# A change to a kernel

A Trainium2 kernel in raw Bass. Each change is traced through the code before it is run; then its result is given, and at the end why.

## The inputs

From the reference program:

~~~python
kernel_name = 'mk_xattn_ffn_d1_seqx_r2_a7e938'
~~~

The reference program's inputs, by name, type and shape:

~~~text
x: float32 [8, 1024, 512]
ctx_1024: float32 [8, 64, 512]
L0_xattn_Wq: float32 [512, 512]
L0_xattn_bq: float32 [512]
L0_xattn_Wk: float32 [512, 512]
L0_xattn_bk: float32 [512]
L0_xattn_Wv: float32 [512, 512]
L0_xattn_bv: float32 [512]
L0_xattn_Wo: float32 [512, 512]
L0_xattn_bo: float32 [512]
L0_ffn_w_freq_real: float32 [512, 512]
L0_ffn_w_freq_imag: float32 [512, 512]
L0_ffn_bias: float32 [512]
~~~

## The kernel

This version passes the check below.

~~~python
from contextlib import ExitStack
import numpy as np
import concourse.bass as bass
from concourse import mybir
F32 = mybir.dt.float32
F32R = mybir.dt.float32r
F16 = mybir.dt.float16
I32 = mybir.dt.int32
ALU = mybir.AluOpType
ACT = mybir.ActivationFunctionType
AX = mybir.AxisListType
RMAX = bass.bass_isa.ReduceOp.max
P = 128
EPS = 1e-5
HIGH, LOW = 0, 1
PASSES = ((HIGH, HIGH), (HIGH, LOW), (LOW, HIGH))
EXPONENT_BITS = 0x7F800000
LN_GAIN = 10
TOP = 13
P_GAIN = 14
STAT1, NORM1, PAIR = -5, -4, -2
VALUES, PROJECT, FORWARD, RESULT = 1, 2, 3, 4
def tables(D):
    a = 2 * (P * np.arange(D // 2 // P)[None, None, :, None] + np.arange(P)[:, None, None, None]) \
        + np.arange(2)[None, :, None, None]
    angle = 2 * np.pi * ((a * np.arange(D // 2)) % D) / D
    return np.stack([np.cos(angle), np.sin(angle)], axis=1).astype(np.float32)
def xattn_ffn_kernel(nc, x, ctx, Wq, bq, Wk, bk, Wv, bv, Wo, bo, w_real, w_imag, bias, cos_sin, identity, out):
    B, S, D = x.shape
    KEYS = ctx.shape[1]
    HEADS = 16
    HD = D // HEADS
    C = D // P
    HALF = D // 2
    PAIRS = HEADS // 2
    HPC = P // HD
    TPB = S // P
    TILES = B * TPB
    TG = 4
    VW = 2 * HD + 2
    SCALE = 1.0 / float(np.sqrt(np.float32(HD)))
    assert TPB == 8 and C == 4 and KEYS * 2 == P and B * KEYS == D and B > 2
    x_groups = x.rearrange("b (g p t) f -> (b g) p t f", p=P, t=TG)
    out_groups = out.rearrange("b (g p t) f -> (b g) p t f", p=P, t=TG)
    stack = ExitStack()
    with stack:
        def sb(name, shape, dt, where=stack):
            return where.enter_context(nc.sbuf_tensor(name, shape, dt))
        def ps(name, shape):
            return stack.enter_context(nc.psum_tensor(name, shape, F32))
        def sem(name):
            return stack.enter_context(nc.semaphore(name))
        key_blocks = sb("key_blocks", [P, 2, B, C, HPC * KEYS], F16)
        value_blocks = sb("value_blocks", [P, 2, B, PAIRS, VW], F16)
        WqT = sb("WqT", [P, 2, C, C, P], F16)
        WoT = sb("WoT", [P, 2, C, C, P], F16)
        ffn = sb("ffn", [P, 2, C, D], F16)
        bo_rows = sb("bo_rows", [P, D], F32)
        bias_rows = sb("bias_rows", [P, D], F32)
        ident = sb("ident", [P, P], F32)
        bias_cols = sb("bias_cols", [P, 3, C], F32)
        peaks = sb("peaks", [P, 3, 8], F32)
        powers = sb("powers", [P, 8], F32)
        gains = sb("gains", [P, 3, 8], F32)
        factors = sb("factors", [P, 4], F32)
        minus_half = sb("minus_half", [P, 1], F32)
        wide = sb("wide", [P, C, D], F32)
        early = ExitStack()
        turned = sb("turned", [P, 2, 2, C, D], F32R, early)
        spectra = turned
        trig = sb("trig", [P, 3, 2, 2, 2, HALF], F32R, early)
        odd = sb("odd", [P, 2, HALF], F32, early)
        sums = sb("sums", [P, 2, D], F32, early)
        columns = sb("columns", [P, 2, 2, 2, 2, 2, P], F32R, early)
        raw = sb("raw", [P, 3, C, D], F32, early)
        keys = sb("keys", [P, C, D], F32, early)
        parts = sb("parts", [P, 2, C, D], F16, early)
        bv_rows = sb("bv_rows", [P, D], F32, early)
        early.close()
        q_sum = sb("q_sum", [P, 2, 2, 2 * P], F32)
        q = sb("q", [P, 2, 2, C, 2 * P], F16)
        shifted = sb("shifted", [P, HEADS, KEYS], F32)
        prob = sb("prob", [P, HEADS * KEYS], F32)
        prob_parts = sb("prob_parts", [P, 2, 2, HEADS * KEYS], F16)
        probT = sb("probT", [P, 2, 2, PAIRS, P], F16)
        o_rows = sb("o_rows", [P, 2, D], F32)
        o_parts = sb("o_parts", [P, 2, 2, D], F16)
        oT = sb("oT", [P, 2, 2, C, P], F16)
        n2 = sb("n2", [P, 2, D], F32)
        n2_parts = sb("n2_parts", [P, 2, 2, D], F16)
        n2T = sb("n2T", [P, 2, 2, C, P], F16)
        most = sb("most", [P, 2, HEADS], F32)
        per_sum = sb("per_sum", [P, 2, HEADS], F32)
        stats = sb("stats", [P, 2, 2, 6], F32)
        moments = sb("moments", [P, 2, 4, 2], F32)
        vareps = sb("vareps", [P, 2, 4], F32)
        rstd = sb("rstd", [P, 2, 4], F32)
        rows = sb("rows", [P, 4, TG, D], F32)
        n1 = sb("n1", [P, 2, D], F32)
        n1_parts = sb("n1_parts", [P, 2, 2, 2, D], F16)
        n1T = sb("n1T", [P, 2, 2, 2, C, P], F16)
        ps_q = ps("ps_q", [P, 2, 2 * P])
        ps_proj = ps("ps_proj", [P, D])
        ps_ffn = ps("ps_ffn", [P, D])
        ps_spare = ps("ps_spare", [P, D])
        ps_s = ps("ps_s", [P, 2, D])
        ps_o = ps("ps_o", [P, PAIRS, P])
        banks = [ps_q[:].rearrange("p a b -> p (a b)"),
                 ps_proj[:], ps_ffn[:], ps_spare[:], ps_s[:, 0, :], ps_s[:, 1, :],
                 ps_o[:, 0:4, :].rearrange("p a b -> p (a b)"), ps_o[:, 4:8, :].rearrange("p a b -> p (a b)")]
        ctx_in, wk_in, wv_in, trig_in, ident_in = map(sem, ("ctx_in", "wk_in", "wv_in", "trig_in", "ident_in"))
        real_in, imag_in, wq_in, wo_in = map(sem, ("real_in", "imag_in", "wq_in", "wo_in"))
        cols_in, bv_in, rows_in = map(sem, ("cols_in", "bv_in", "rows_in"))
        turn_made, key_made, value_made, g_made, a_made = map(sem, ("turn_made", "key_made", "value_made", "g_made", "a_made"))
        turn_hi, turn_lo, key_kept, value_kept = map(sem, ("turn_hi", "turn_lo", "key_kept", "value_kept"))
        trig_hi, trig_lo, trig_neg, cols_hi, cols_lo = map(sem, ("trig_hi", "trig_lo", "trig_neg", "cols_hi", "cols_lo"))
        g_odd, g_sum, g_hi, g_lo, a_odd, a_sum = map(sem, ("g_odd", "g_sum", "g_hi", "g_lo", "a_odd", "a_sum"))
        peak_own, peak_all, gain_ready, chain = map(sem, ("peak_own", "peak_all", "gain_ready", "chain"))
        bound_ready, query_ready = map(sem, ("bound_ready", "query_ready"))
        part_hi, part_lo, weight_turned, keys_spread, values_spread = map(
            sem, ("part_hi", "part_lo", "weight_turned", "keys_spread", "values_spread"))
        filled, ones_set, ffn_hi, ffn_lo = map(sem, ("filled", "ones_set", "ffn_hi", "ffn_lo"))
        bn1, mv1, ve1, rs1, n1_made, n1_hi, n1_lo = map(sem, ("bn1", "mv1", "ve1", "rs1", "n1_made", "n1_hi", "n1_lo"))
        q_made, q_kept, q_hi, q_lo = map(sem, ("q_made", "q_kept", "q_hi", "q_lo"))
        s_made, s_max, s_shifted, p_made, p_hi, p_lo = map(
            sem, ("s_made", "s_max", "s_shifted", "p_made", "p_hi", "p_lo"))
        o_made, o_rec, o_kept, o_hi, o_lo = map(sem, ("o_made", "o_rec", "o_kept", "o_hi", "o_lo"))
        proj_made, xb_made, x2_made, bn2, mv2, ve2, rs2 = map(
            sem, ("proj_made", "xb_made", "x2_made", "bn2", "mv2", "ve2", "rs2"))
        n2_made, n2_hi, n2_lo, ffn_made, x2b_made, y_made = map(
            sem, ("n2_made", "n2_hi", "n2_lo", "ffn_made", "x2b_made", "y_made"))
        x_in, y_out, n1_turned, p_turned, o_turned, n2_turned = (
            [sem(f"{name}_{turn}") for turn in range(2)]
            for name in ("x_in", "y_out", "n1_turned", "p_turned", "o_turned", "n2_turned"))
        def due(eng, *waits, alone=False):
            waits = [(semaphore, value) for semaphore, value in waits if not isinstance(value, int) or value > 0]
            if alone and any(not isinstance(value, int) for _, value in waits):
                waits = [(semaphore, value if isinstance(value, int) else eng.to_reg(value)) for semaphore, value in waits]
                eng.wait_ge(waits[0][0], 1)
            for semaphore, value in waits:
                eng.wait_ge(semaphore, value)
        def steps(eng, step, first=STAT1 - 2):
            for k in range(first, TPB):
                step(0, k)
            with eng.Fori(1, B - 1) as b:
                for k in range(TPB):
                    step(b, k)
            for k in range(TPB * (B - 1), TILES + RESULT):
                step(0, k)
        def on(b, k):
            return not isinstance(b, int) or 0 <= k < TILES
        def at(b, k):
            return b * TPB + k
        def row_tile(b, k):
            group = k // TG
            return rows[:, ((b + group // 2) % 2) * 2 + group % 2, k % TG, :]
        PQ, PB, PK, PV, PO, PA, PBIAS = range(7)
        SCORES, PROJ, FFN, QUERY = range(4)
        block = stack.enter_context(nc.Block())
        def rounds(b, t, each=TPB):
            return b * (each // 2) + t // 2
        @block.sync
        def _(sp):
            weight_rows = "(r p) f -> p r f"
            spectrum_rows = "(c p a) o -> a p c o"
            sp.dma_start(raw[:, 0], ctx.rearrange("b k f -> (b k) f").rearrange(weight_rows, p=P)).then_inc(ctx_in, 16)
            sp.dma_start(ident[:], identity).then_inc(ident_in, 16)
            sp.dma_start(raw[:, 1], Wk.rearrange(weight_rows, p=P)).then_inc(wk_in, 16)
            with nc.allow_non_contiguous_dma(reason="two biases as columns, 4 KB"):
                sp.dma_start(bias_cols[:, 0, :], bq.rearrange("(c p) -> p c", p=P)).then_inc(cols_in, 16)
                sp.dma_start(bias_cols[:, 1, :], bk.rearrange("(c p) -> p c", p=P)).then_inc(cols_in, 16)
            sp.dma_start(wide[:].rearrange("p r n -> p (r n)"), cos_sin).then_inc(trig_in, 16)
            sp.dma_start(raw[:, 2], Wv.rearrange(weight_rows, p=P)).then_inc(wv_in, 16)
            sp.dma_start(bv_rows[:], bv.partition_broadcast(P)).then_inc(bv_in, 16)
            sp.dma_start(bo_rows[:], bo.partition_broadcast(P)).then_inc(rows_in, 16)
            sp.dma_start(bias_rows[:], bias.partition_broadcast(P)).then_inc(rows_in, 16)
            sp.wait_ge(turn_made, C)
            for a in range(2):
                sp.dma_start(raw[:, 0, 2 * a:2 * a + 2, :], w_real.rearrange(spectrum_rows, p=P, a=2)[a]).then_inc(real_in, 16)
            sp.wait_ge(turn_made, 2 * C)
            for a in range(2):
                sp.dma_start(raw[:, 1, 2 * a:2 * a + 2, :], w_imag.rearrange(spectrum_rows, p=P, a=2)[a]).then_inc(imag_in, 16)
            sp.wait_ge(turn_made, 3 * C)
            sp.dma_start(raw[:, 2], Wq.rearrange(weight_rows, p=P)).then_inc(wq_in, 16)
            for n, turned_weight in enumerate((WqT, WoT)):
                sp.wait_ge(part_lo, 3 + n)
                if n == 0:
                    sp.dma_start(raw[:, 2], Wo.rearrange(weight_rows, p=P)).then_inc(wo_in, 16)
                sp.dma_start_transpose(turned_weight[:].rearrange("p a r c o -> p (a r c) o"),
                                       parts[:].rearrange("p a r f -> p (a r f)")).then_inc(weight_turned, 16)
            sp.wait_ge(g_made, 2 * C)
            sp.wait_ge(weight_turned, 32)
            sp.wait_ge(g_hi, 2 * C)
            sp.wait_ge(g_lo, 2 * C)
            def step(b, k):
                if on(b, k - FORWARD):
                    t = k - FORWARD
                    due(sp, (n2_lo, at(b, t) + 1),
                            (ffn_made, at(b, t) - 1), alone=True)
                    sp.dma_start_transpose(n2T[:, t % 2].rearrange("p a c n -> p (a c) n"),
                                           n2_parts[:, t % 2].rearrange("p a f -> p (a f)")).then_inc(n2_turned[t % 2], 16)
                if (k - RESULT) % TG == TG - 1 and on(b, k - RESULT):
                    t = k - RESULT
                    due(sp, (y_made, at(b, t) + 1), alone=True)
                    group = t // TG
                    sp.dma_start(out_groups[b * (TPB // TG) + group],
                                 rows[:, ((b + group // 2) % 2) * 2 + group % 2]).then_inc(y_out[group % 2], 16)
                if (k - STAT1 + 2) % TG == 0 and on(b, k - STAT1 + 2):
                    group = (k - STAT1 + 2) // TG
                    due(sp, (y_out[group % 2], rounds(b, group - 4, TPB // TG) * 16 + 16), alone=True)
                    sp.dma_start(rows[:, ((b + group // 2) % 2) * 2 + group % 2],
                                 x_groups[b * (TPB // TG) + group]).then_inc(x_in[group % 2], 16)
                if (k - NORM1) % 2 == 1 and on(b, k - NORM1):
                    t = k - NORM1
                    ring = (t // 2) % 2
                    due(sp, (n1_lo, at(b, t) + 1),
                            (q_made, at(b, t) - 3), alone=True)
                    sp.dma_start_transpose(n1T[:, ring].rearrange("p a t c n -> p (a t c) n"),
                                           n1_parts[:, ring].rearrange("p a t f -> p (a t f)")).then_inc(n1_turned[ring], 16)
                if on(b, k - VALUES):
                    t = k - VALUES
                    due(sp, (o_lo, at(b, t) + 1),
                            (proj_made, at(b, t) - 1), alone=True)
                    sp.dma_start_transpose(oT[:, t % 2].rearrange("p a c n -> p (a c) n"),
                                           o_parts[:, t % 2].rearrange("p a f -> p (a f)")).then_inc(o_turned[t % 2], 16)
                if on(b, k):
                    due(sp, (p_lo, at(b, k) + 1),
                            (o_made, at(b, k) - 1), alone=True)
                    sp.dma_start_transpose(probT[:, k % 2].rearrange("p a g n -> p (a g) n"),
                                           prob_parts[:, k % 2].rearrange("p a f -> p (a f)")).then_inc(p_turned[k % 2], 16)
            steps(sp, step)
            for done in y_out:
                sp.wait_ge(done, TILES // TG // 2 * 16)
        @block.gpsimd
        def _(pool):
            pool.memset(minus_half[:], -0.5).then_inc(filled, 1)
            pool.memset(value_blocks[:].rearrange("p a b g w -> p (a b g w)").bitcast(F32), 0.0).then_inc(filled, 1)
            pool.memset(key_blocks[:].rearrange("p a b c w -> p (a b c w)").bitcast(F32), 0.0).then_inc(filled, 1)
            pool.wait_ge(filled, 3)
            for head in range(2):
                rows_of = slice(head * KEYS, head * KEYS + KEYS)
                pool.memset(value_blocks[rows_of, HIGH, :, :, 2 * HD + head:2 * HD + head + 1], 1.0).then_inc(ones_set, 1)
            pool.wait_ge(ones_set, 2)
            peaks_seen = [0]
            def peak_of_all(col):
                peaks_seen[0] += 1
                pool.wait_ge(peak_own, peaks_seen[0])
                pool.partition_all_reduce(peaks[:, 1, col:col + 1], peaks[:, 0, col:col + 1], P, RMAX).then_inc(peak_all, 1)
            def rest(to, whole, high):
                return pool.tensor_tensor(to, whole, high, ALU.subtract)
            peak_of_all(PBIAS)
            peak_of_all(PK)
            for n in range(4):
                for which in range(2):
                    pool.wait_ge(cols_hi, 2 * n + which + 1)
                    rest(columns[:, n % 2, which, LOW].rearrange("p a c o -> p (a c) o"),
                         raw[:, which].rearrange("p r (o a) -> p r o a", a=2)[:, :, P * (n % 2):P * (n % 2) + P, n // 2],
                         columns[:, n % 2, which, HIGH].rearrange("p a c o -> p (a c) o").bitcast(F32)).then_inc(cols_lo, 1)
                if n < 3:
                    peak_of_all((PV, PQ, PO)[n])
            def deviation(b, t, moments_made, sum_made, done, norm):
                slot = slice(t % 4, t % 4 + 1)
                due(pool, (moments_made, at(b, t) + 1), alone=True)
                pool.tensor_scalar(vareps[:, norm, slot], moments[:, norm, t % 4, 1:2], EPS, 2.0 ** (-2 * LN_GAIN),
                                   ALU.add, ALU.mult).then_inc(sum_made, 1)
                due(pool, (sum_made, at(b, t) + 1), alone=True)
                pool.tensor_tensor(rstd[:, norm, slot], vareps[:, norm, slot], minus_half[:], ALU.pow).then_inc(done, 1)
            def step(b, k):
                if on(b, k - FORWARD):
                    t = k - FORWARD
                    due(pool, (n2_hi, at(b, t) + 1), alone=True)
                    rest(n2_parts[:, t % 2, LOW], n2[:, t % 2], n2_parts[:, t % 2, HIGH]).then_inc(n2_lo, 1)
                if on(b, k - STAT1):
                    deviation(b, k - STAT1, mv1, ve1, rs1, 0)
                if on(b, k - FORWARD):
                    t = k - FORWARD
                    due(pool, (n2_made, at(b, t) + 1), alone=True)
                    row = row_tile(b, t)
                    pool.tensor_tensor(row, row, bias_rows[:], ALU.add).then_inc(x2b_made, 1)
                if on(b, k - NORM1):
                    t = k - NORM1
                    due(pool, (n1_hi, at(b, t) + 1), alone=True)
                    rest(n1_parts[:, (t // 2) % 2, LOW, t % 2], n1[:, t % 2],
                         n1_parts[:, (t // 2) % 2, HIGH, t % 2]).then_inc(n1_lo, 1)
                    if k == NORM1:
                        pool.wait_ge(rows_in, 32)
                    row = row_tile(b, t)
                    pool.tensor_tensor(row, row, bo_rows[:], ALU.add).then_inc(xb_made, 1)
                if on(b, k - PAIR):
                    t = k - PAIR
                    due(pool, (q_hi, at(b, t) + 1), alone=True)
                    half = slice(2 * (t % 2), 2 * (t % 2) + 2)
                    rest(q[:, (t // 2) % 2, LOW, half], q_sum[:, t % 2], q[:, (t // 2) % 2, HIGH, half]).then_inc(q_lo, 1)
                if on(b, k - PROJECT):
                    deviation(b, k - PROJECT, mv2, ve2, rs2, 1)
            for k in range(STAT1 - 2, -2):
                step(0, k)
            peak_of_all(PA)
            steps(pool, step, first=-2)
        @block.scalar
        def _(act):
            def high(to, whole, col=None):
                if col is None:
                    return act.activation(to, whole, ACT.Copy)
                return act.activation(to, whole, ACT.Identity, bias=0.0, scale=gains[:, 1, col:col + 1])
            def turn(n):
                act.wait_ge(turn_made, n + 1)
                high(turned[:, min(n // C, 1), HIGH, n % C], banks[n % 8 if n < 8 else 4 + n % C]).then_inc(turn_hi, 1)
            for n in range(2 * C):
                turn(n)
            act.wait_ge(trig_in, 16)
            tables_in = wide[:].rearrange("p (t r) n -> p t (r n)", t=2)
            trig_flat = trig[:].rearrange("p t s a c n -> p t s (a c n)")
            high(trig_flat[:, 0:2, HIGH], tables_in).then_inc(trig_hi, 1)
            act.wait_ge(cols_in, 32)
            for j in range(C):
                act.wait_ge(key_made, j + 1)
                act.activation(keys[:, j], banks[j], ACT.Identity, bias=bias_cols[:, 1, j:j + 1]).then_inc(key_kept, 1)
            for n in range(2 * C, 3 * C):
                turn(n)
            act.wait_ge(trig_hi, 1)
            act.mul(trig_flat[:, 2, HIGH], trig_flat[:, 0, HIGH].bitcast(F32), -1.0)
            act.wait_ge(trig_lo, 1)
            act.mul(trig_flat[:, 2, LOW], trig_flat[:, 0, LOW].bitcast(F32), -1.0).then_inc(trig_neg, 1)
            def column_parts(n):
                if n == 0:
                    act.wait_ge(real_in, 32)
                    act.wait_ge(imag_in, 32)
                if n >= 2:
                    act.wait_ge(g_made, 2 * n - 2)
                for which in range(2):
                    high(columns[:, n % 2, which, HIGH].rearrange("p a c o -> p (a c) o"),
                         raw[:, which].rearrange("p r (o a) -> p r o a", a=2)[:, :, P * (n % 2):P * (n % 2) + P, n // 2]
                         ).then_inc(cols_hi, 1)
            def spectrum(n):
                bank = banks[(4 + n) % 8]
                act.wait_ge(g_made, n + 1)
                if n >= 2:
                    act.wait_ge(g_sum, 2 * n - 2)
                act.activation(odd[:, n % 2], bank[:, HALF:], ACT.Copy).then_inc(g_odd, 1)
                act.wait_ge(g_sum, 2 * n + 2)
                if n == 0:
                    act.wait_ge(value_made, C)
                high(spectra[:, n % 2, HIGH, n // 2], sums[:, n % 2]).then_inc(g_hi, 1)
            def split(n, whole, col):
                act.wait_ge(gain_ready, n + 1)
                high(parts[:, HIGH], whole, col).then_inc(part_hi, 1)
            column_parts(0)
            column_parts(1)
            split(0, keys[:], PK)
            spectrum(0)
            spectrum(1)
            column_parts(2)
            act.wait_ge(keys_spread, 8)
            split(1, wide[:], PV)
            spectrum(2)
            spectrum(3)
            column_parts(3)
            act.wait_ge(values_spread, 8)
            split(2, raw[:, 2], PQ)
            spectrum(4)
            spectrum(5)
            act.wait_ge(weight_turned, 16)
            split(3, raw[:, 2], PO)
            spectrum(6)
            spectrum(7)
            def matrix(n):
                act.wait_ge(a_made, n + 1)
                if n >= 2:
                    act.wait_ge(a_sum, 2 * n - 2)
                act.activation(odd[:, n % 2], banks[4 + n][:, HALF:], ACT.Copy).then_inc(a_odd, 1)
            def step(b, k):
                if on(b, k - FORWARD):
                    t = k - FORWARD
                    due(act, (n2_made, at(b, t) + 1))
                    due(act, (n2_turned[t % 2], rounds(b, t) * 16))
                    high(n2_parts[:, t % 2, HIGH], n2[:, t % 2]).then_inc(n2_hi, 1)
                if on(b, k - NORM1):
                    t = k - NORM1
                    due(act, (n1_made, at(b, t) + 1))
                    due(act, (n1_turned[t // 2 % 2], rounds(b, t // 2, TPB // 2) * 16))
                    high(n1_parts[:, (t // 2) % 2, HIGH, t % 2], n1[:, t % 2]).then_inc(n1_hi, 1)
                if on(b, k):
                    if k == 0 and isinstance(b, int):
                        act.wait_ge(query_ready, 2)
                    due(act, (s_shifted, at(b, k) + 1))
                    due(act, (p_lo, at(b, k)))
                    act.activation(prob[:], shifted[:].rearrange("p h n -> p (h n)"), ACT.Exp,
                                   scale=factors[:, SCORES:SCORES + 1]).then_inc(p_made, 1)
                    act.wait_ge(p_made, at(b, k) + 1)
                    due(act, (p_turned[k % 2], rounds(b, k) * 16))
                    act.activation(prob_parts[:, k % 2, HIGH], prob[:], ACT.Copy, scale=2.0 ** P_GAIN).then_inc(p_hi, 1)
                if on(b, k - PAIR):
                    t = k - PAIR
                    if k == PAIR:
                        act.wait_ge(query_ready, 2)
                    due(act, (q_made, at(b, t) + 1))
                    due(act, (q_lo, at(b, t) - 1))
                    for i in range(2):
                        j = 2 * (t % 2) + i
                        last = act.activation(q_sum[:, t % 2, i], ps_q[:, i], ACT.Identity,
                                              bias=bias_cols[:, 2, j:j + 1], scale=factors[:, QUERY:QUERY + 1])
                    last.then_inc(q_kept, 1)
                    act.wait_ge(q_kept, at(b, t) + 1)
                    due(act, (s_made, at(b, t // 2 * 2) - 2))
                    high(q[:, (t // 2) % 2, HIGH, 2 * (t % 2):2 * (t % 2) + 2], q_sum[:, t % 2]).then_inc(q_hi, 1)
                if on(b, k - VALUES):
                    t = k - VALUES
                    due(act, (o_kept, at(b, t) + 1))
                    due(act, (o_turned[t % 2], rounds(b, t) * 16))
                    high(o_parts[:, t % 2, HIGH], o_rows[:, t % 2]).then_inc(o_hi, 1)
            for n in range(C):
                matrix(n)
            for k in range(STAT1 - 2, -2):
                step(0, k)
            act.wait_ge(gain_ready, 5)
            high(ffn[:, HIGH], wide[:], PA).then_inc(ffn_hi, 1)
            steps(act, step, first=-2)
        @block.vector
        def _(dve):
            links = [0]
            def link(instruction):
                links[0] += 1
                instruction.then_inc(chain, 1)
                dve.wait_ge(chain, links[0])
            def rest(to, whole, high):
                return dve.tensor_tensor(to, whole, high, ALU.subtract)
            def turn(n):
                dve.wait_ge(turn_hi, n + 1)
                rest(turned[:, min(n // C, 1), LOW, n % C], banks[n % 8 if n < 8 else 4 + n % C],
                     turned[:, min(n // C, 1), HIGH, n % C].bitcast(F32)).then_inc(turn_lo, 1)
            def own_peak(col, whole):
                dve.tensor_reduce(peaks[:, 0, col:col + 1], whole, AX.X, ALU.max,
                                  apply_absolute_value=True).then_inc(peak_own, 1)
            def power(col, number, clipped=False):
                if not clipped:
                    dve.wait_ge(peak_all, number)
                    link(dve.tensor_scalar(peaks[:, 2, col:col + 1], peaks[:, 1, col:col + 1], 1e-30, None, ALU.max))
                link(dve.tensor_scalar(powers[:, col:col + 1].bitcast(I32), peaks[:, 2, col:col + 1].bitcast(I32),
                                       EXPONENT_BITS, None, ALU.bitwise_and))
                link(dve.reciprocal(gains[:, 0, col:col + 1], powers[:, col:col + 1]))
            def gain(col):
                dve.tensor_scalar(gains[:, 1, col:col + 1], gains[:, 0, col:col + 1], 2.0 ** TOP, None,
                                  ALU.mult).then_inc(gain_ready, 1)
            def split_rest(n, to, whole, high, col, hi_done, lo_done):
                dve.wait_ge(hi_done, n + 1)
                dve.scalar_tensor_tensor(out=to, in0=whole, scalar=gains[:, 1, col:col + 1], in1=high,
                                         op0=ALU.mult, op1=ALU.subtract).then_inc(lo_done, 1)
            for n in range(2 * C):
                turn(n)
            dve.wait_ge(trig_hi, 1)
            tables_in = wide[:].rearrange("p (t r) n -> p t (r n)", t=2)
            trig_flat = trig[:].rearrange("p t s a c n -> p t s (a c n)")
            rest(trig_flat[:, 0:2, LOW], tables_in, trig_flat[:, 0:2, HIGH].bitcast(F32)).then_inc(trig_lo, 1)
            dve.wait_ge(cols_in, 32)
            own_peak(PBIAS, bias_cols[:, 0, :])
            dve.wait_ge(key_kept, C)
            own_peak(PK, keys[:].rearrange("p c n -> p (c n)"))
            for n in range(2 * C, 3 * C):
                turn(n)
            power(PK, 2)
            gain(PK)
            dve.wait_ge(bv_in, 16)
            dve.wait_ge(trig_lo, 1)
            for r in range(C):
                dve.wait_ge(value_made, r + 1)
                dve.tensor_tensor(wide[:, r], banks[r], bv_rows[:], ALU.add).then_inc(value_kept, 1)
            def spread_keys():
                dve.wait_ge(filled, 3)
                dve.wait_ge(part_lo, 1)
                for part in range(2):
                    for h in range(HPC):
                        of = slice(HD * h, HD * h + HD)
                        dve.tensor_copy(key_blocks[of, part, :, :, KEYS * h:KEYS * h + KEYS],
                                        parts[of, part].rearrange("p c (b n) -> p b c n", b=B)).then_inc(keys_spread, 1)
            def spread_values():
                dve.wait_ge(ones_set, 2)
                dve.wait_ge(part_lo, 2)
                for part in range(2):
                    for b in range(2):
                        for h in range(2):
                            dve.tensor_copy(
                                value_blocks[KEYS * h:KEYS * h + KEYS, part, b::2, :, HD * h:HD * h + HD],
                                parts[KEYS * b:KEYS * b + KEYS, part].rearrange("p r (g h d) -> p r g h d", h=2, d=HD)[:, :, :, h]
                            ).then_inc(values_spread, 1)
            def spectrum(n):
                bank = banks[(4 + n) % 8]
                dve.wait_ge(g_odd, n + 1)
                if n >= 2:
                    dve.wait_ge(g_hi, n - 1)
                for half, op in enumerate((ALU.add, ALU.subtract)):
                    dve.tensor_tensor(sums[:, n % 2, HALF * half:HALF * half + HALF], bank[:, :HALF], odd[:, n % 2],
                                      op).then_inc(g_sum, 1)
                dve.wait_ge(g_hi, n + 1)
                rest(spectra[:, n % 2, LOW, n // 2], sums[:, n % 2],
                     spectra[:, n % 2, HIGH, n // 2].bitcast(F32)).then_inc(g_lo, 1)
            spectrum(0)
            dve.wait_ge(value_kept, C)
            own_peak(PV, wide[:].rearrange("p c n -> p (c n)"))
            split_rest(0, parts[:, LOW], keys[:], parts[:, HIGH], PK, part_hi, part_lo)
            spectrum(1)
            spread_keys()
            power(PV, 3)
            gain(PV)
            spectrum(2)
            split_rest(1, parts[:, LOW], wide[:], parts[:, HIGH], PV, part_hi, part_lo)
            dve.wait_ge(wq_in, 16)
            own_peak(PQ, raw[:, 2].rearrange("p c n -> p (c n)"))
            spectrum(3)
            power(PBIAS, 1)
            power(PQ, 4)
            spread_values()
            gain(PQ)
            link(dve.scalar_tensor_tensor(out=peaks[:, 2, PB:PB + 1], in0=peaks[:, 2, PQ:PQ + 1], scalar=float(D),
                                          in1=peaks[:, 2, PBIAS:PBIAS + 1], op0=ALU.mult, op1=ALU.add))
            power(PB, 0, clipped=True)
            link(dve.tensor_scalar(gains[:, 1, PB:PB + 1], gains[:, 0, PB:PB + 1], 2.0 ** (TOP + 1), None, ALU.mult))
            dve.tensor_scalar(bias_cols[:, 2, :], bias_cols[:, 0, :], gains[:, 1, PB:PB + 1], None, ALU.mult)
            dve.tensor_scalar(factors[:, QUERY:QUERY + 1], powers[:, PQ:PQ + 1], gains[:, 1, PB:PB + 1],
                              2.0 ** -(TOP + LN_GAIN), ALU.mult, ALU.mult).then_inc(query_ready, 1)
            dve.tensor_scalar(factors[:, SCORES:SCORES + 1], powers[:, PB:PB + 1], powers[:, PK:PK + 1],
                              SCALE * 2.0 ** -(2 * TOP + 1), ALU.mult, ALU.mult).then_inc(query_ready, 1)
            spectrum(4)
            split_rest(2, parts[:, LOW], raw[:, 2], parts[:, HIGH], PQ, part_hi, part_lo)
            dve.wait_ge(wo_in, 16)
            own_peak(PO, raw[:, 2].rearrange("p c n -> p (c n)"))
            spectrum(5)
            power(PO, 5)
            gain(PO)
            link(dve.tensor_scalar(factors[:, PROJ:PROJ + 1], powers[:, PV:PV + 1], powers[:, PO:PO + 1],
                                   2.0 ** -(2 * TOP), ALU.mult, ALU.mult))
            spectrum(6)
            split_rest(3, parts[:, LOW], raw[:, 2], parts[:, HIGH], PO, part_hi, part_lo)
            spectrum(7)
            def stat(row, t, first_done, done, norm, count):
                dve.bn_stats(stats[:, norm, t % 2], row).then_inc(first_done, 1)
                due(dve, (first_done, count), alone=True)
                dve.bn_aggr(moments[:, norm, t % 4], stats[:, norm, t % 2]).then_inc(done, 1)
            def normal(to, row, t, norm):
                return dve.tensor_scalar(to, row, moments[:, norm, t % 4, 0:1], rstd[:, norm, t % 4:t % 4 + 1],
                                         ALU.subtract, ALU.mult)
            def step(b, k):
                if on(b, k - RESULT):
                    t = k - RESULT
                    row = row_tile(b, t)
                    due(dve, (ffn_made, at(b, t) + 1))
                    due(dve, (x2b_made, at(b, t) + 1))
                    dve.scalar_tensor_tensor(out=row, in0=ps_ffn[:], scalar=factors[:, FFN:FFN + 1], in1=row,
                                             op0=ALU.mult, op1=ALU.add).then_inc(y_made, 1)
                if on(b, k - FORWARD):
                    t = k - FORWARD
                    due(dve, (rs2, at(b, t) + 1))
                    due(dve, (n2_lo, at(b, t) - 1))
                    normal(n2[:, t % 2], row_tile(b, t), t, 1).then_inc(n2_made, 1)
                if on(b, k - NORM1):
                    t = k - NORM1
                    due(dve, (rs1, at(b, t) + 1))
                    due(dve, (n1_lo, at(b, t) - 1))
                    normal(n1[:, t % 2], row_tile(b, t), t, 0).then_inc(n1_made, 1)
                if on(b, k):
                    due(dve, (s_made, at(b, k) + 1))
                    scores = ps_s[:].rearrange("p a (h n) -> p (a h) n", n=KEYS)
                    dve.tensor_reduce(most[:, k % 2], scores, AX.X, ALU.max).then_inc(s_max, 1)
                    dve.wait_ge(s_max, at(b, k) + 1)
                    due(dve, (p_made, at(b, k)))
                    dve.tensor_tensor(shifted[:], scores, most[:, k % 2].unsqueeze(2).to_broadcast([P, HEADS, KEYS]),
                                      ALU.subtract).then_inc(s_shifted, 1)
                if on(b, k - STAT1):
                    t = k - STAT1
                    if t % TG == 0:
                        due(dve, (x_in[t // TG % 2], rounds(b, t // TG, TPB // TG) * 16 + 16), alone=True)
                    stat(row_tile(b, t), t, bn1, mv1, 0, at(b, t) + 1)
                if on(b, k - VALUES):
                    t = k - VALUES
                    due(dve, (o_made, at(b, t) + 1))
                    dve.reciprocal(per_sum[:, t % 2].rearrange("p (g h) -> p g h", h=2),
                                   ps_o[:, :, 2 * HD:VW]).then_inc(o_rec, 1)
                    dve.wait_ge(o_rec, at(b, t) + 1)
                    due(dve, (o_lo, at(b, t) - 1))
                    dve.tensor_tensor(
                        o_rows[:, t % 2].rearrange("p (g h d) -> p g h d", h=2, d=HD),
                        ps_o[:, :, 0:2 * HD].rearrange("p g (h d) -> p g h d", h=2),
                        per_sum[:, t % 2].rearrange("p (g h) -> p g h", h=2).unsqueeze(3).to_broadcast([P, PAIRS, 2, HD]),
                        ALU.mult).then_inc(o_kept, 1)
                if on(b, k):
                    due(dve, (p_hi, at(b, k) + 1))
                    dve.scalar_tensor_tensor(out=prob_parts[:, k % 2, LOW], in0=prob[:], scalar=2.0 ** P_GAIN,
                                             in1=prob_parts[:, k % 2, HIGH], op0=ALU.mult,
                                             op1=ALU.subtract).then_inc(p_lo, 1)
                if on(b, k - VALUES):
                    t = k - VALUES
                    due(dve, (o_hi, at(b, t) + 1))
                    rest(o_parts[:, t % 2, LOW], o_rows[:, t % 2], o_parts[:, t % 2, HIGH]).then_inc(o_lo, 1)
                if on(b, k - PROJECT):
                    t = k - PROJECT
                    row = row_tile(b, t)
                    due(dve, (proj_made, at(b, t) + 1))
                    due(dve, (xb_made, at(b, t) + 1))
                    dve.scalar_tensor_tensor(out=row, in0=ps_proj[:], scalar=factors[:, PROJ:PROJ + 1], in1=row,
                                             op0=ALU.mult, op1=ALU.add).then_inc(x2_made, 1)
                    due(dve, (x2_made, at(b, t) + 1), alone=True)
                    stat(row, t, bn2, mv2, 1, at(b, t) + 1)
            for n in range(C):
                dve.wait_ge(a_odd, n + 1)
                for half, op in enumerate((ALU.add, ALU.subtract)):
                    if n == 0 and half == 0:
                        dve.wait_ge(part_lo, 2)
                    dve.tensor_tensor(wide[:, n, HALF * half:HALF * half + HALF], banks[4 + n][:, :HALF], odd[:, n % 2],
                                      op).then_inc(a_sum, 1)
            for k in range(STAT1 - 2, -2):
                step(0, k)
            dve.wait_ge(a_sum, 2 * C)
            own_peak(PA, wide[:].rearrange("p c n -> p (c n)"))
            power(PA, 6)
            gain(PA)
            split_rest(0, ffn[:, LOW], wide[:], ffn[:, HIGH], PA, ffn_hi, ffn_lo)
            link(dve.tensor_scalar(factors[:, FFN:FFN + 1], powers[:, PA:PA + 1], 2.0 ** -(TOP + LN_GAIN) / D, None, ALU.mult))
            steps(dve, step, first=-2)
        @block.tensor
        def _(pe):
            def turn(n, slot):
                for r in range(C):
                    last = pe.transpose(banks[n % 8 if n < 8 else 4 + n % C][:, P * r:P * r + P],
                                        raw[:, slot, r, P * (n % C):P * (n % C) + P], ident[:])
                last.then_inc(turn_made, 1)
            pe.wait_ge(ident_in, 16)
            for slot, arrived in enumerate((ctx_in, wk_in)):
                pe.wait_ge(arrived, 16)
                for n in range(C * slot, C * slot + C):
                    turn(n, slot)
            pe.wait_ge(turn_lo, 2 * C)
            for j in range(C):
                for c in range(C):
                    for i, (left, right) in enumerate(PASSES):
                        last = pe.matmul(banks[j], turned[:, 1, left, c, P * j:P * j + P], turned[:, 0, right, c],
                                         start=(c == 0 and i == 0), stop=(c == C - 1 and i == 2))
                last.then_inc(key_made, 1)
            pe.wait_ge(wv_in, 16)
            for n in range(2 * C, 3 * C):
                turn(n, 2)
            pe.wait_ge(turn_lo, 3 * C)
            for r in range(C):
                pe.wait_ge(key_kept, r + 1)
                for c in range(C):
                    for i, (left, right) in enumerate(PASSES):
                        last = pe.matmul(banks[r], turned[:, 0, left, c, P * r:P * r + P], turned[:, 1, right, c],
                                         start=(c == 0 and i == 0), stop=(c == C - 1 and i == 2))
                last.then_inc(value_made, 1)
            pe.wait_ge(trig_neg, 1)
            for n in range(2 * C):
                quarter, imaginary = n // 2, n % 2
                if not imaginary:
                    pe.wait_ge(cols_lo, 2 * quarter + 2)
                if 4 <= n:
                    pe.wait_ge(value_kept, C)
                bank = banks[(4 + n) % 8]
                for parity in range(2):
                    products = [(which, table, c, left, right)
                                for which, table in enumerate((1, 2) if imaginary else (0, 1))
                                for c in range(2) for left, right in PASSES]
                    for i, (which, table, c, left, right) in enumerate(products):
                        last = pe.matmul(bank[:, HALF * parity:HALF * parity + HALF],
                                         columns[:, quarter % 2, which, left, parity, c],
                                         trig[:, table, right, parity, c],
                                         start=(i == 0), stop=(i == len(products) - 1))
                last.then_inc(g_made, 1)
            pe.wait_ge(g_lo, 2 * C)
            for n in range(C):
                for parity in range(2):
                    products = [(which, c, left, right) for c in range(2) for which in range(2) for left, right in PASSES]
                    for i, (which, c, left, right) in enumerate(products):
                        last = pe.matmul(banks[4 + n][:, HALF * parity:HALF * parity + HALF],
                                         spectra[:, which, left, 2 * parity + c, P * n:P * n + P],
                                         trig[:, which, right, parity, c],
                                         start=(i == 0), stop=(i == len(products) - 1))
                last.then_inc(a_made, 1)
            pe.wait_ge(a_sum, 2 * C)
            def step(b, k):
                if on(b, k):
                    if k == 0 and isinstance(b, int):
                        pe.wait_ge(keys_spread, 8)
                    due(pe, (q_lo, at(b, k // 2 * 2) + 2))
                    due(pe, (s_shifted, at(b, k)))
                    for j in range(C):
                        for i, (left, right) in enumerate(PASSES):
                            last = pe.matmul(ps_s[:, j // 2, 2 * P * (j % 2):2 * P * (j % 2) + 2 * P],
                                             q[:, (k // 2) % 2, left, j, P * (k % 2):P * (k % 2) + P],
                                             key_blocks[:, right, b + k // TPB if not isinstance(b, int) else k // TPB, j],
                                             start=(i == 0), stop=(i == 2))
                    last.then_inc(s_made, 1)
                if on(b, k - PAIR):
                    t = k - PAIR
                    if k == PAIR:
                        pe.wait_ge(weight_turned, 16)
                    due(pe, (n1_turned[t // 2 % 2], rounds(b, t // 2, TPB // 2) * 16 + 16))
                    due(pe, (q_kept, at(b, t)))
                    for i in range(2):
                        j = 2 * (t % 2) + i
                        for c in range(C):
                            for n, (left, right) in enumerate(PASSES):
                                last = pe.matmul(ps_q[:, i], WqT[:, left, j, c], n1T[:, (t // 2) % 2, right, :, c, :],
                                                 start=(c == 0 and n == 0), stop=(c == C - 1 and n == 2))
                    last.then_inc(q_made, 1)
                if on(b, k - VALUES):
                    t = k - VALUES
                    if t == 0 and isinstance(b, int):
                        pe.wait_ge(values_spread, 8)
                    due(pe, (p_turned[t % 2], rounds(b, t) * 16 + 16))
                    due(pe, (o_kept, at(b, t)))
                    batch = b + t // TPB if not isinstance(b, int) else t // TPB
                    for g in range(PAIRS):
                        for i, (left, right) in enumerate(PASSES):
                            width = VW if right == HIGH else 2 * HD
                            last = pe.matmul(ps_o[:, g, :width], probT[:, t % 2, left, g],
                                             value_blocks[:, right, batch, g, :width],
                                             start=(i == 0), stop=(i == 2))
                    last.then_inc(o_made, 1)
                if on(b, k - PROJECT):
                    t = k - PROJECT
                    if t == 0 and isinstance(b, int):
                        pe.wait_ge(weight_turned, 32)
                    due(pe, (o_turned[t % 2], rounds(b, t) * 16 + 16))
                    due(pe, (x2_made, at(b, t)))
                    for c in range(C):
                        for i, (left, right) in enumerate(PASSES):
                            last = pe.matmul(ps_proj[:], oT[:, t % 2, left, c], WoT[:, right, :, c, :],
                                             start=(c == 0 and i == 0), stop=(c == C - 1 and i == 2))
                    last.then_inc(proj_made, 1)
                if on(b, k - FORWARD):
                    t = k - FORWARD
                    if t == 0 and isinstance(b, int):
                        pe.wait_ge(ffn_lo, 1)
                    due(pe, (n2_turned[t % 2], rounds(b, t) * 16 + 16))
                    due(pe, (y_made, at(b, t)))
                    for c in range(C):
                        for i, (left, right) in enumerate(PASSES):
                            last = pe.matmul(ps_ffn[:], n2T[:, t % 2, left, c], ffn[:, right, c],
                                             start=(c == 0 and i == 0), stop=(c == C - 1 and i == 2))
                    last.then_inc(ffn_made, 1)
            steps(pe, step)
_INS = ["x", "ctx_1024", "L0_xattn_Wq", "L0_xattn_bq", "L0_xattn_Wk", "L0_xattn_bk", "L0_xattn_Wv", "L0_xattn_bv",
        "L0_xattn_Wo", "L0_xattn_bo", "L0_ffn_w_freq_real", "L0_ffn_w_freq_imag", "L0_ffn_bias"]
def kernel(**inputs):
    import numpy as _np
    import concourse.bacc as _bacc
    from concourse import mybir as _mybir
    from concourse.bass_utils import run_bass_kernel_spmd as _run
    nc = _bacc.Bacc("TRN2", target_bir_lowering=False, num_devices=1)
    arrays, args = {}, []
    def given(name, a):
        arrays[name] = a
        args.append(nc.dram_tensor(name, a.shape, _mybir.dt.from_np(a.dtype), kind="ExternalInput").ap())
    for name in _INS:
        given(f"in_{name}_dram", _np.ascontiguousarray(inputs[name]))
    width = inputs["x"].shape[-1]
    given("cos_sin_dram", _np.ascontiguousarray(tables(width).reshape(P, -1)))
    given("identity_dram", _np.eye(P, dtype=_np.float32))
    shape = inputs["x"].shape
    args.append(nc.dram_tensor("out_dram", shape, _mybir.dt.float32, kind="ExternalOutput").ap())
    xattn_ffn_kernel(nc, *args)
    r = _run(nc, [arrays], core_ids=[0])
    return r.results[0]["out_dram"]
~~~

## The check

Each version is built for the chip and then run in the instruction-level simulator with its race detector on. The run must end, and the outputs must be finite and agree with the reference within bounds. A version can fail by a data race, a semaphore race, a deadlock, NaN or inf, wrong values, a read of memory that it has not written, or a refusal by the build. The simulator fills memory that was never written with NaN and refuses most reads of bytes that still belong to an earlier tile.

## Change 1, to the kernel above

~~~diff
--- before.py
+++ after.py
@@ -36,7 +36,8 @@
     HPC = P // HD
     TPB = S // P
     TILES = B * TPB
-    TG = 4
+    TG = 2
+    GROUPS = TPB // TG
     VW = 2 * HD + 2
     SCALE = 1.0 / float(np.sqrt(np.float32(HD)))
     assert TPB == 8 and C == 4 and KEYS * 2 == P and B * KEYS == D and B > 2
@@ -95,7 +96,7 @@
         moments = sb("moments", [P, 2, 4, 2], F32)
         vareps = sb("vareps", [P, 2, 4], F32)
         rstd = sb("rstd", [P, 2, 4], F32)
-        rows = sb("rows", [P, 4, TG, D], F32)
+        rows = sb("rows", [P, 2 * GROUPS, TG, D], F32)
         n1 = sb("n1", [P, 2, D], F32)
         n1_parts = sb("n1_parts", [P, 2, 2, 2, D], F16)
         n1T = sb("n1T", [P, 2, 2, 2, C, P], F16)
@@ -151,9 +152,10 @@
             return not isinstance(b, int) or 0 <= k < TILES
         def at(b, k):
             return b * TPB + k
+        def slot_of(b, group):
+            return ((b + group // GROUPS) % 2) * GROUPS + group % GROUPS
         def row_tile(b, k):
-            group = k // TG
-            return rows[:, ((b + group // 2) % 2) * 2 + group % 2, k % TG, :]
+            return rows[:, slot_of(b, k // TG), k % TG, :]
         PQ, PB, PK, PV, PO, PA, PBIAS = range(7)
         SCORES, PROJ, FFN, QUERY = range(4)
         block = stack.enter_context(nc.Block())
@@ -203,13 +205,13 @@
                     t = k - RESULT
                     due(sp, (y_made, at(b, t) + 1), alone=True)
                     group = t // TG
-                    sp.dma_start(out_groups[b * (TPB // TG) + group],
-                                 rows[:, ((b + group // 2) % 2) * 2 + group % 2]).then_inc(y_out[group % 2], 16)
+                    sp.dma_start(out_groups[b * GROUPS + group],
+                                 rows[:, slot_of(b, group)]).then_inc(y_out[group % 2], 16)
                 if (k - STAT1 + 2) % TG == 0 and on(b, k - STAT1 + 2):
                     group = (k - STAT1 + 2) // TG
-                    due(sp, (y_out[group % 2], rounds(b, group - 4, TPB // TG) * 16 + 16), alone=True)
-                    sp.dma_start(rows[:, ((b + group // 2) % 2) * 2 + group % 2],
-                                 x_groups[b * (TPB // TG) + group]).then_inc(x_in[group % 2], 16)
+                    due(sp, (y_out[group % 2], rounds(b, group - 2 * GROUPS, GROUPS) * 16 + 16), alone=True)
+                    sp.dma_start(rows[:, slot_of(b, group)],
+                                 x_groups[b * GROUPS + group]).then_inc(x_in[group % 2], 16)
                 if (k - NORM1) % 2 == 1 and on(b, k - NORM1):
                     t = k - NORM1
                     ring = (t // 2) % 2
@@ -568,7 +570,7 @@
                 if on(b, k - STAT1):
                     t = k - STAT1
                     if t % TG == 0:
-                        due(dve, (x_in[t // TG % 2], rounds(b, t // TG, TPB // TG) * 16 + 16), alone=True)
+                        due(dve, (x_in[t // TG % 2], rounds(b, t // TG, GROUPS) * 16 + 16), alone=True)
                     stat(row_tile(b, t), t, bn1, mv1, 0, at(b, t) + 1)
                 if on(b, k - VALUES):
                     t = k - VALUES
~~~

### Trace

1. The hunks, in order.
   - `TG = 4` becomes 2, with new `GROUPS = TPB // TG` = 4.
   - `rows` becomes `[P, 2 * GROUPS, TG, D]`, that is `[128, 8, 2, 512]`.
   - New `slot_of` feeds `row_tile`.
   - The SP store uses `slot_of` and `b * GROUPS + group`, still on `y_out[group % 2]`.
   - The SP load waits for `group - 2 * GROUPS` on `y_out[group % 2]` and increments `x_in[group % 2]`.
   - The DVE wait on `x_in[t // TG % 2]` uses `GROUPS`.

2. Shapes. The assertion gives C = 4, so D = 512; KEYS = 64, B = 8, TILES = 64. `rows` held 4*4*512*4 = 32768 bytes per partition and now holds 8*2*512*4 = 32768. Space is unchanged. `x_groups` and `out_groups` rearrange with the same t=2, so tile contents permute alike on input and output, and groups do not cross a batch (4 per batch).

3. Slots. `slot_of(0, g)` for g = 0..7 gives 0..7, and g = 8 returns to 0. In the loop, the load at k = 1 has group (1+7)//2 = 4, slot ((b+1)%2)*4 + 0, and DRAM index 4b+4. The store at k = 1 has t = -3, group -2, slot ((b-1)%2)*4 + 2, and index 4b-2. Tile t = -3 in `row_tile` has group -2 and inner index 1, the same slot. The addressing agrees.

4. Load times. The condition `(k - STAT1 + 2) % TG == 0` is (k+7)%2 == 0, so odd k. Group 0 loads at k = -7, group 1 at -5, group 2 at -3, group 3 at -1, group 4 at 1. Group G loads at k = 2G-7, and groups of one parity are now four steps apart instead of eight under the old numbering.

5. Is `x_in[0]` shared by two loads in flight? Group 0 increments it by 16 at k = -7 and group 2 by 16 at k = -3. DVE's wait for tile 0 is rounds(0, 0, 4)*16+16 = 16; for tile 4 (group 2) it is 32. The question is what SP waits for between the two issues.
   - At k = -7: no store; the y_out value is rounds(0, -8, 4)*16+16 = -48, dropped by `due`. The n1 transpose needs on(0, -3), false.
   - At k = -5: the group 1 load likewise has no wait; k-NORM1 = -1, `on` is false, so no transpose.
   - At k = -3: the group 2 load comes in the step before the n1 transpose. Its y_out value is rounds(0, -6, 4)*16+16 = -32, dropped. Only afterwards comes the wait on `n1_lo` for tile 1.

   So nothing stands between the issues of groups 0 and 2.

6. Could another engine's order still place DVE's tile 0 wait first? That wait is at DVE's step k = -5, after the `a_odd` and `a_sum` work. Before `steps`, SP waited only for `g_made`, `weight_turned`, `g_hi` and `g_lo`, and no semaphore that follows DVE's x_in wait. The wait for 16 can therefore find both DMAs pending. The Trainium skill's DMA page states that when two DMAs in flight share a semaphore, early engine completions of the later one can fill the count, and that completion is not first-in first-out per issuing engine. Sixteen may be made of parts of group 0 and group 2, while `bn_stats` reads slot 0. Group 3 loads at k = -1, after the n1 transpose wait on tile 1's `n1_lo`, which Pool sends only after its own wait for tile 2's `mv1`. Tile 2's wait on `x_in[1]` is at DVE step k = -3, and DVE's normal for tile 1 at that step precedes that stat. Tile 2's `mv1` comes after that wait, so groups 1 and 3 are ordered.

7. The old numbers as a contrast, checked on the lines: with TG = 4, group 0 loaded at k = -7 and group 2 at k = 1. SP passed `n1_lo` for tiles 1 and 3 at k = -3 and -1, and those follow DVE's tile 0 stat. The separation that made two semaphores enough came from that distance, which is now halved.

8. A middle trip for `x_in`: group with first tile T is awaited at DVE step T-5. The same-parity successor loads at k = T-3. Before it SP passes `p_lo` for tile T-4, which DVE produces after its stat of T+1. For T >= 4 the wait on T is behind it, so the steady loop closes for the loads; the opening trip with T = 0 does not.

9. `y_out` in the steady loop. Store of group g happens when (k-4)%2 == 1 with t = 2g+1, at k = 2g+5. The load of group g+8 waits for that store at k = 2g+9. The store of group g+2, same parity and same semaphore, is also at k = 2g+9, and its lines precede the load's wait within the step. For g = 0: stores 0 and 2 go out at k = 5 and 9, then load 8 waits `y_out[0]` >= 16. Does any wait on `y_out[0]` stand between the two stores? The load at k = 5 is group 6, with value rounds(0, -2, 4)*16+16 = 0, dropped; k = 7 waits on `y_out[1]`, group 7, value 0, dropped. So no wait on `y_out[0]` that counts store 0 stands between the two stores. But SP's `o_lo` wait for tile 5 at k = 6 follows, through `o_made` and `p_turned`, a transpose that SP issued after store 0, so store 0 has likely finished before store 2 goes out.

10. Other users of the row slots: `row` updates by Pool and DVE follow the same tile index, and each slot's reuse distance is 16 tiles as before, so no new conflict arises beyond the semaphores. The final waits on `y_out` are 64//2//2*16 = 256 for each of two semaphores; 32 groups give 16 stores each, 256, so the run ends.

11. Forecast: addresses, sizes and totals agree and nothing blocks. The first trouble is on `x_in[0]`, where DVE's wait for 16 can be met by increments of group 0 or group 2, on every schedule. The underlying reads of `rows` are then also unordered with the DMA, but the semaphore itself is the ambiguous object, so a semaphore race is the likelier report, with a data race second.

Verdict before the run: it fails with a semaphore race (chance of passing: 4 in 100).

### Result

The version failed with a semaphore race.

~~~text
SemaphoreRace: DVE (I-2132) waits for semaphore $182 x_in_0 >= 16, which can be met by SP (I-79) (incremented it to 16) and also by SP (I-81) (incremented it to 32): on hardware the wait may pass after either.
~~~

## Trying a fix

Steps 5 and 6 found it: `x_in_0` ($182) >= 16 is DVE's tile 0 wait, and SP's I-79 and I-81 are the unseparated loads of groups 0 and 2. Step 9 looks at the same sharing on `y_out`. Both need `GROUPS` semaphores, restoring the old eight-step distance.

~~~diff
--- before.py
+++ after.py
@@ -131,7 +131,8 @@
         n2_made, n2_hi, n2_lo, ffn_made, x2b_made, y_made = map(
             sem, ("n2_made", "n2_hi", "n2_lo", "ffn_made", "x2b_made", "y_made"))
-        x_in, y_out, n1_turned, p_turned, o_turned, n2_turned = (
+        x_in, y_out = ([sem(f"{name}_{turn}") for turn in range(GROUPS)] for name in ("x_in", "y_out"))
+        n1_turned, p_turned, o_turned, n2_turned = (
             [sem(f"{name}_{turn}") for turn in range(2)]
-            for name in ("x_in", "y_out", "n1_turned", "p_turned", "o_turned", "n2_turned"))
+            for name in ("n1_turned", "p_turned", "o_turned", "n2_turned"))
         def due(eng, *waits, alone=False):
             waits = [(semaphore, value) for semaphore, value in waits if not isinstance(value, int) or value > 0]
@@ -207,10 +208,10 @@
                     group = t // TG
                     sp.dma_start(out_groups[b * GROUPS + group],
-                                 rows[:, slot_of(b, group)]).then_inc(y_out[group % 2], 16)
+                                 rows[:, slot_of(b, group)]).then_inc(y_out[group % GROUPS], 16)
                 if (k - STAT1 + 2) % TG == 0 and on(b, k - STAT1 + 2):
                     group = (k - STAT1 + 2) // TG
-                    due(sp, (y_out[group % 2], rounds(b, group - 2 * GROUPS, GROUPS) * 16 + 16), alone=True)
+                    due(sp, (y_out[group % GROUPS], (b + (group - 2 * GROUPS) // GROUPS) * 16 + 16), alone=True)
                     sp.dma_start(rows[:, slot_of(b, group)],
-                                 x_groups[b * GROUPS + group]).then_inc(x_in[group % 2], 16)
+                                 x_groups[b * GROUPS + group]).then_inc(x_in[group % GROUPS], 16)
                 if (k - NORM1) % 2 == 1 and on(b, k - NORM1):
                     t = k - NORM1
@@ -233,5 +234,5 @@
             steps(sp, step)
             for done in y_out:
-                sp.wait_ge(done, TILES // TG // 2 * 16)
+                sp.wait_ge(done, TILES // TG // GROUPS * 16)
         @block.gpsimd
         def _(pool):
@@ -571,5 +572,5 @@
                     t = k - STAT1
                     if t % TG == 0:
-                        due(dve, (x_in[t // TG % 2], rounds(b, t // TG, GROUPS) * 16 + 16), alone=True)
+                        due(dve, (x_in[t // TG % GROUPS], (b + t // TG // GROUPS) * 16 + 16), alone=True)
                     stat(row_tile(b, t), t, bn1, mv1, 0, at(b, t) + 1)
                 if on(b, k - VALUES):
~~~

Load g+4 is issued at k = 2g+1, after SP's `n1_lo` wait for tile 2g+3, which follows DVE's wait for group g. Store g+4 comes at 2g+13, after the load's wait at 2g+9. Each `y_out` ends at 8*16 = 128, and the first loop wait is 16. Space in `rows` is unchanged. Four more semaphores are needed, 98 in all with those of the other lists, below 256; a reserved range is the small remaining risk. Chance of passing: 93 in 100.

The patched version passed the check.

The pass confirms that the patched version builds and runs without a reported race; it was not run on a chip. The patch cures the fault: no wait is added between the transfers and `TG = 2` stays, for four more semaphores. The `y_out` hunks were not tested alone. "Both need `GROUPS` semaphores" is too strong: on `x_in` an SP wait between the competing transfers would also separate them, and on `y_out` SP's `o_lo` waits already stand between the stores. No other place to mend shows.

## Why change 1 failed

The deciding rule is the one that the Trainium skill's DMA page gives for two DMAs in flight on one semaphore: parts of both can fill the count. An increment that a wait did not count is safe when ordered after that wait or after the increments it counted. Before the change, SP waited on `n1_lo`, which follows DVE's wait for tile 0, between the loads of groups 0 and 2. On a chip `bn_stats` could thus read stale rows, so harm is real.

The trace in hindsight. The forecast was right. Step 5 decided it, with step 6 placing DVE's wait.

One false phrase, in step 6: "SP waited only for `g_made`, `weight_turned`, `g_hi` and `g_lo`". SP also waited on `turn_made` (4, 8, 12) and `part_lo` (3, 4); all precede DVE's `x_in` wait, so the finding stands.

The result settles `x_in_0`. On `x_in[1]` (step 6) and `y_out` (step 9) the code shows no such race, and the message reports none; in the patched version each semaphore serves every fourth group.

To carry over. When a change moves the issue of DMAs that share a semaphore, as smaller and more frequent groups do, check for each wait that every transfer it does not count is issued after that wait is known to have passed, or after the transfers it counts are known to have finished, in the opening trips as well as the steady loop.
